# A change to a kernel

A Trainium2 kernel in Tile for eight cores. Each change is traced through the code before it is run; then its result is given, and at the end why.

## The kernel

This version passes the check below. Parts that the changes do not touch are left out, as marked.

~~~python
import concourse.bass as bass
import concourse.tile as tile
from concourse import mybir
from concourse.libnrt import get_dma_mask_from_physical, logical_to_physical_core_id
from concourse.kernels.custom_comms.mesh import tile_mesh_allgather_device
BF = mybir.dt.bfloat16
F32 = mybir.dt.float32
F16 = mybir.dt.float16
I32 = mybir.dt.int32
I16 = mybir.dt.int16
I8 = mybir.dt.int8
U32 = mybir.dt.uint32
ACT = mybir.ActivationFunctionType
ALU = mybir.AluOpType
AX = mybir.AxisListType
ET = mybir.EngineType
GROUPS = [list(range(8))]
KV = 77
SAFE = 128
def input_shard_spec():
    return {
        "x": (("core_a", "core_b"), "hbm", None),
        "ctx_768": (("core_a", "core_b"), None, None),
    }
def kernel(tc, ins, outs):
    nc = tc.nc
    out = outs[0]
    with (
        tc.sbuf_pool(name="const", bufs=1) as cp,
        tc.sbuf_pool(name="work", bufs=1) as wp,
        tc.sbuf_pool(name="rot", bufs=2) as rp,
        tc.psum_pool(name="psA", bufs=2) as pa,
        tc.psum_pool(name="psB", bufs=3) as pb,
        tc.psum_pool(name="psC", bufs=1) as pc,
    ):
        _body(tc, nc, ins, out, cp, wp, rp, pa, pb, pc)
def _body(tc, nc, ins, out, cp, wp, rp, pa, pb, pc):
    ins = {k: v[:] for k, v in ins.items()}
    V, S, G, T = nc.vector, nc.scalar, nc.gpsimd, nc.tensor
    def psA(dtype=F32, shape=None, name="psA"):
        return pa.tile(shape or [128, 2, 512], dtype, name=name, tag="A")
    def psB(dtype=F32, shape=None, name="psB"):
        return pb.tile(shape or [128, 512], dtype, name=name, tag="B")
    def psC(dtype=F32, shape=None, name="psC"):
        return pc.tile(shape or [128, 512], dtype, name=name, tag="C")
    def bg(n=4000):
        return tc.high_priority(offset=-n)
    def ct(shape, dtype, name):
        return cp.tile(shape, dtype, name=name)
    x_sb = ct([128, 4, 256], BF, "x_sb")
# ... lines 51 to 53 left out
    def wload(name, k, n, eng=nc.sync, nm=None, cols=None, tag=None):
        src = ins[name]
        p = src.shape[0] // k
        t = cp.tile([p, k, n], BF, name=nm or name, tag=tag or nm or name)
        s = src if cols is None else src[:, cols[0]:cols[1]]
        eng.dma_start(out=t[:], in_=s.rearrange("(k p) n -> p k n", p=p))
        return t
# ... lines 61 to 71 left out
    Wo0 = wload("L0_xattn_Wo", 2, 256)
    Wg = wload("L0_ffn_Wg", 2, 8)
    bb = ct([128, 3, 256], BF, "bb")
    for i, nm in enumerate(("L0_xattn_bo", "L1_xattn_b_out", "L1_ffn_b_out")):
# ... lines 76 to 78 left out
    Win = wload("L1_ffn_W_in", 2, 1024)
    Wout = wload("L1_ffn_W_out", 8, 256)
# ... lines 81 to 85 left out
    def load_experts(es):
        for e in es:
            if e % 2 == 0:
                load_experts.grp = cp.tile([128, 4, 2048], BF, name=f"mw{e}", tag=f"mw{e // 2}")
            grp = load_experts.grp
            w1 = grp[:, (e % 2) * 2, :].rearrange("p (k f) -> p k f", k=2)
            nc.sync.dma_start(out=w1, in_=ins["L0_ffn_W1"][e].rearrange("(k p) f -> p k f", p=128))
            w2 = grp[:, (e % 2) * 2 + 1, :].rearrange("p (k f) -> p k f", k=8)
            nc.sync.dma_start(out=w2, in_=ins["L0_ffn_W2"][e].rearrange("(k p) f -> p k f", p=128))
            W1.append(w1)
            W2.append(w2)
# ... lines 97 to 99 left out
    ident = ct([128, 128], BF, "ident")
    G.memset(ident[:], 0.0)
    G.affine_select(out=ident[:], in_=ident[:], compare_op=ALU.not_equal, fill=1.0, base=0,
                    pattern=[[-1, 128]], channel_multiplier=1)
    ident16 = ct([128, 128], F16, "ident16")
    G.memset(ident16[:], 0.0)
    G.affine_select(out=ident16[:], in_=ident16[:], compare_op=ALU.not_equal, fill=1.0, base=0,
                    pattern=[[-1, 128]], channel_multiplier=1)
# ... lines 108 to 115 left out
    G.affine_select(out=M0[:], in_=M0[:], compare_op=ALU.is_ge, fill=0.0, base=0,
                    pattern=[[-16, 8]], channel_multiplier=1)
    G.affine_select(out=M0[:], in_=M0[:], compare_op=ALU.is_ge, fill=0.0, base=15,
                    pattern=[[16, 8]], channel_multiplier=-1)
# ... lines 120 to 123 left out
    MV = ct([128, 10, 16], BF, "MV")
    G.memset(MV[:], 1.0)
    G.affine_select(out=MV[:], in_=MV[:], compare_op=ALU.is_ge, fill=0.0, base=0,
                    pattern=[[128, 10], [-77, 16]], channel_multiplier=1)
    G.affine_select(out=MV[:], in_=MV[:], compare_op=ALU.is_ge, fill=0.0, base=76,
                    pattern=[[-128, 10], [77, 16]], channel_multiplier=-1)
    U = ct([128, 128], BF, "U")
    G.memset(U[:], 1.0)
    G.affine_select(out=U[:], in_=U[:], compare_op=ALU.is_gt, fill=0.0, base=0,
                    pattern=[[1, 128]], channel_multiplier=-1)
# ... lines 134 to 138 left out
    G.tensor_copy(out=identf[:], in_=ident[:])
# ... lines 140 to 144 left out
    def ln_tiles(nm):
        return (wp.tile([128, 4, 6], F32, name=nm + "st"), wp.tile([128, 4, 2], F32, name=nm + "mv"),
                wp.tile([128, 4], F32, name=nm + "rs"), wp.tile([128, 4], F32, name=nm + "nm"))
    def ln_stats(src, tiles, c):
        st, mv = tiles[0:2]
        V.bn_stats(out=st[:, c, :], in_=src[:, c, :])
        V.bn_aggr(out=mv[:, c, :], in_=st[:, c, :])
    def ln_rs(tiles, lo, hi):
        st, mv, rs, nm = tiles
        S.activation(rs[:, lo:hi], mv[:, lo:hi, 1], ACT.Ln, bias=eps[:])
        S.activation(rs[:, lo:hi], rs[:, lo:hi], ACT.Exp, scale=-0.5)
        V.scalar_tensor_tensor(out=nm[:, lo:hi], in0=mv[:, lo:hi, 0], scalar=-1.0, in1=rs[:, lo:hi],
                               op0=ALU.mult, op1=ALU.mult)
    def ln_apply(src, dst, tiles, c, eng):
        st, mv, rs, nm = tiles
        if eng == "v":
            V.tensor_scalar(out=dst[:, c, :], in0=src[:, c, :], scalar1=mv[:, c, 0:1], scalar2=rs[:, c:c + 1],
                            op0=ALU.subtract, op1=ALU.mult)
        else:
            S.activation(dst[:, c, :], src[:, c, :], ACT.Identity, bias=nm[:, c:c + 1], scale=rs[:, c:c + 1])
    def groups(ns):
        out = []
        for i, n in enumerate(ns):
            if out and out[-1][2] == n:
                out[-1] = (out[-1][0], i + 1, n)
            else:
                out.append((i, i + 1, n))
        return out
    def cpy(eng, out, in_):
        if eng == "s":
            S.copy(out=out, in_=in_)
        else:
            V.tensor_copy(out=out, in_=in_)
    def transpose_half(dst, src, h, eng, bias=None):
        f16 = src.dtype == F16
        ps = psB(F16 if f16 else BF, [128, 2, 512])
        for c in range(2):
            for k in range(2):
                T.transpose(ps[:, k, c * 128:(c + 1) * 128], src[:, 2 * h + c, k * 128:(k + 1) * 128],
                            ident16[:] if f16 else ident[:])
        if bias is None:
            cpy(eng, dst[:, :, h * 256:(h + 1) * 256], ps[:, :, 0:256])
        else:
            V.tensor_scalar(out=dst[:, 0, h * 256:(h + 1) * 256], in0=ps[:, 0, 0:256], scalar1=bias[:, 0:1], scalar2=None,
                            op0=ALU.add)
            S.activation(dst[:, 1, h * 256:(h + 1) * 256], ps[:, 1, 0:256], ACT.Identity, bias=bias[:, 1:2])
    def regs(engines, src, mn, mxv):
        why = "sums of at most 512 tokens of this core"
        _, vals = nc.values_load_multi_w_load_instructions(
            src, engines=engines, min_val=mn, max_val=mxv, skip_runtime_bounds_check_because=why)
        return vals
    def flag(rec, nm):
        ok = wp.tile([128, 64], BF, name=nm + "ok")
        r2 = rec[:].rearrange("p c h -> p (c h)")
        V.tensor_scalar(out=ok[:], in0=r2, scalar1=1e-30, scalar2=None, op0=ALU.is_ge)
        V.scalar_tensor_tensor(out=ok[:], in0=r2, scalar=1e25, in1=ok[:], op0=ALU.is_le, op1=ALU.mult)
        ps = psB()
        T.matmul(ps[0:1, 0:64], lhsT=ones[:, 0:1], rhs=ok[:], start=True, stop=True)
        fl = wp.tile([1, 1], I32, name=nm + "fl")
        V.tensor_reduce(out=fl[:], in_=ps[0:1, 0:64], axis=AX.X, op=ALU.min)
        return fl
    def unsafe(fl):
        return regs([ET.PE, ET.Activation, ET.DVE], fl[0:1, 0:1], 0, 128)[0] < SAFE
    def softmax_rows(sf, halves):
        n = 16 // halves
        m = wp.tile([128, 16], F32, name="gmax")
# ... lines 211 to 217 left out
        pb_ = wp.tile([128, 1280], BF, name="gp", tag="b8a")
# ... lines 219 to 224 left out
    S.copy(out=ctxT[:], in_=psx[0:96, 0:256].rearrange("p (k c) -> p k c", k=2)[:, :, 0:KV])
    V.tensor_copy(out=cpad[:, :, 256:256 + KV], in_=psx[0:96, 0:256].rearrange("p (k c) -> p k c", k=2)[:, :, 0:KV])
# ... lines 227 to 229 left out
    V.tensor_copy(out=bT0[:], in_=psb[:, 0:8])
    bqT, bkT, bvT = bT0[:, 0:2], bT0[:, 2:4], bT0[:, 6:8]
    ln0 = ln_tiles("ln0")
    xn0 = wp.tile([128, 4, 256], F16, name="xn0", tag="u1")
    xT0 = wp.tile([128, 2, 512], F16, name="xT0", tag="u2")
# ... lines 235 to 241 left out
    for m in range(2):
        ps = psB()
        for k in range(2):
            T.matmul(ps[:, 0:KV], lhsT=Wk0[:, k, m * 128:(m + 1) * 128], rhs=ctxT[:, k, :], start=k == 0, stop=k == 1)
        kT = rp.tile([128, KV], F16, name="kT0")
        V.tensor_scalar(out=kT[:], in0=ps[:, 0:KV], scalar1=bkT[:, m:m + 1], scalar2=None, op0=ALU.add)
        (V, G)[m].tensor_tensor(out=kbd0[:, m, 0:616].rearrange("p (i c) -> p i c", c=KV),
                        in0=kT[:].unsqueeze(1).to_broadcast([128, 8, KV]),
                        in1=M0[:].unsqueeze(2).to_broadcast([128, 8, KV]), op=ALU.mult)
    qT0 = wp.tile([128, 2, 512], F16, name="qT0", tag="u3")
    for m in range(2):
        ps = psB()
# ... lines 254 to 259 left out
    PT0 = wp.tile([128, 10, 512], BF, name="PT0", tag="pt")
    for jj in range(5):
        ps = psA()
# ... lines 263 to 274 left out
        ps = psB()
# ... lines 276 to 285 left out
    tg = ct([128, 4], F32, "tg")
# ... lines 287 to 289 left out
    V.tensor_scalar(out=tg[:], in0=tg[:], scalar1=1.0, scalar2=None, op0=ALU.add)
    V.reciprocal(tg[:], tg[:])
    V.tensor_scalar(out=tg[:], in0=tg[:], scalar1=-2.0, scalar2=1.0, op0=ALU.mult, op1=ALU.add)
    xTr = wp.tile([128, 2, 512], BF, name="xTr", tag="u5")
    for k in range(2):
        ps = psC(BF, [128, 1024])
# ... lines 296 to 298 left out
    ps = psC()
# ... lines 300 to 302 left out
    wgs = ct([128, 2, 2, 8], BF, "wgs")
    V.scalar_tensor_tensor(out=wgf[:], in0=ps[:, 0:8].unsqueeze(1).to_broadcast([128, 2, 8]), scalar=-1.0 / 256.0,
                           in1=Wg[:], op0=ALU.mult, op1=ALU.add)
    V.tensor_copy(out=wgs[:, :, 0, :], in_=wgf[:])
    V.tensor_tensor(out=wgs[:, :, 1, :], in0=wgf[:], in1=wgs[:, :, 0, :], op=ALU.subtract)
    boB = ct([128, 2, 128], BF, "boB")
    V.tensor_copy(out=boB[:], in_=bT0[:, 4:6].unsqueeze(2).to_broadcast([128, 2, 128]))
    woT = ct([128, 2, 256], BF, "woT")
    ps = psC(BF, [128, 1024])
    for k in range(2):
        for m in range(2):
            T.transpose(ps[:, k * 256 + m * 128:k * 256 + (m + 1) * 128], Wo0[:, m, k * 128:(k + 1) * 128], ident[:])
    cpy("v", woT[:], ps[:, 0:512].rearrange("p (k n) -> p k n", k=2))
    ps = psC()
    for m in range(2):
        for i, (k, s) in enumerate([(0, 0), (0, 1), (1, 0), (1, 1)]):
            T.matmul(ps[:, m * 8:(m + 1) * 8], lhsT=woT[:, k, m * 128:(m + 1) * 128], rhs=wgs[:, k, s, :],
                     start=i == 0, stop=i == 3)
    for i, (k, s) in enumerate([(0, 0), (0, 1), (1, 0), (1, 1)]):
        T.matmul(ps[:, 16:24], lhsT=boB[:, k, :], rhs=wgs[:, k, s, :], start=i == 0, stop=i == 3)
    wwf = ct([128, 2, 8], F32, "wwf")
    wws = ct([128, 2, 2, 8], BF, "wws")
    V.tensor_scalar(out=wwf[:], in0=ps[:, 0:16].rearrange("p (m e) -> p m e", m=2), scalar1=tg[:, 0:1], scalar2=None,
                    op0=ALU.mult)
    V.tensor_copy(out=wws[:, :, 0, :], in_=wwf[:])
    V.tensor_tensor(out=wws[:, :, 1, :], in0=wwf[:], in1=wws[:, :, 0, :], op=ALU.subtract)
    blog = ct([128, 8], F32, "blog")
    V.tensor_scalar(out=blog[:], in0=ps[:, 16:24], scalar1=tg[:, 0:1], scalar2=None, op0=ALU.mult)
    tgb = ct([128, 3, 256], F32, "tgb")
    for i, g in enumerate((0, 1, 3)):
        G.tensor_scalar(out=tgb[:, i, :], in0=bb[:, i, :], scalar1=tg[:, g:g + 1], scalar2=None, op0=ALU.mult)
    on0 = wp.tile([128, 4, 256], F16, name="on0", tag="u4")
    oT0 = wp.tile([128, 2, 512], F16, name="oT0", tag="u6")
    x1 = wp.tile([128, 4, 256], F32, name="x1", tag="f1")
    for c in range(4):
        G.tensor_tensor(out=x1[:, c, :], in0=x_sb[:, c, :], in1=tgb[:, 0, :], op=ALU.add)
    xh1 = wp.tile([128, 4, 256], BF, name="xh1")
    ln1 = ln_tiles("ln1")
    xTs = wp.tile([128, 2, 1280], BF, name="xTs")
    G.memset(xTs[:, :, 1024:1280], 0.0)
    rec0 = wp.tile([128, 4, 16], F32, name="rec0")
    def pv0(c):
        ps = psB()
        for m in range(2):
            for j in range(5):
                h0, h1 = hr0[j]
                T.matmul(ps[:, m * 136 + h0 * 17:m * 136 + (h1 + 1) * 17], lhsT=PT0[:, m * 5 + j, c * 128:(c + 1) * 128],
                         rhs=Vbd0[:, m * 5 + j, 0:h1 - h0 + 1, :].rearrange("p i d -> p (i d)"),
                         start=m + j == 0, stop=m * 5 + j == 9, skip_group_check=True)
        pv = ps[:, 0:272].rearrange("p (h d) -> p h d", d=17)
        rec = rec0[:, c, :]
        V.reciprocal(rec, pv[:, :, 16])
        V.tensor_tensor(out=on0[:, c, :].rearrange("p (h d) -> p h d", d=16), in0=pv[:, :, 0:16],
                        in1=rec.unsqueeze(2).to_broadcast([128, 16, 16]), op=ALU.mult)
    lg = wp.tile([128, 4, 8], F32, name="lg")
    mx = wp.tile([128, 4, 8], F32, name="mx")
    ix = wp.tile([128, 4, 8], U32, name="ix")
    ixf = wp.tile([128, 4, 2], F32, name="ixf")
    oh = wp.tile([128, 2, 4, 2, 8], BF, name="oh")
    sel = wp.tile([128, 2, 4, 8], BF, name="sel")
    sp = wp.tile([128, 4, 2, 8], F32, name="sp")
    sl = wp.tile([128, 4, 2], F32, name="sl")
    tots = wp.tile([128, 2, 4, 8], F32, name="tots")
    def wo0(c):
        ps = psB()
        for k in range(2):
            T.matmul(ps[:, 0:256], lhsT=oT0[:, k, c * 128:(c + 1) * 128], rhs=Wo0[:, k, :], start=k == 0, stop=k == 1)
        V.scalar_tensor_tensor(out=x1[:, c, :], in0=ps[:, 0:256], scalar=tg[:, 0:1], in1=x1[:, c, :],
                               op0=ALU.mult, op1=ALU.add)
        ln_stats(x1, ln1, c)
    fl0 = []
    def route(flagged):
        for c in range(4):
            pv0(c)
            if flagged and c == 3:
                fl0.append(flag(rec0, "f0"))
            if c % 2:
                transpose_half(oT0, on0, c // 2, None, bvT)
        psl = psB()
        for c in range(4):
            ck = slice(c * 128, (c + 1) * 128)
            lst = [(xTr[:, k, ck], wgs[:, k, s, :]) for k in range(2) for s in range(2)]
            lst += [(oT0[:, k, ck], wws[:, k, s, :]) for k in range(2) for s in range(2)]
            for i, (l, r) in enumerate(lst):
                T.matmul(psl[:, c * 8:c * 8 + 8], lhsT=l, rhs=r, start=i == 0, stop=i == len(lst) - 1)
        V.tensor_tensor(out=lg[:], in0=psl[:, 0:32].rearrange("p (c e) -> p c e", e=8),
                        in1=blog[:].unsqueeze(1).to_broadcast([128, 4, 8]), op=ALU.add)
        for c in range(4):
            V.max(out=mx[:, c, :], in_=lg[:, c, :])
        for c in range(4):
            V.max_index(out=ix[:, c, :], in_max=mx[:, c, :], in_values=lg[:, c, :])
        V.tensor_copy(out=ixf[:], in_=ix[:, :, 0:2])
        for i, op in enumerate((ALU.is_equal, ALU.is_gt)):
            V.tensor_tensor(out=oh[:, i], in0=iota8[:].unsqueeze(1).unsqueeze(1).to_broadcast([128, 4, 2, 8]),
                            in1=ixf[:].unsqueeze(3).to_broadcast([128, 4, 2, 8]), op=op)
        V.tensor_tensor(out=sel[:], in0=oh[:, :, :, 0, :], in1=oh[:, :, :, 1, :], op=ALU.add)
        psp = psB()
        T.matmul(psp[:, 0:32], lhsT=U[:], rhs=sel[:, 0].rearrange("p c e -> p (c e)"), start=True, stop=False)
        T.matmul(psp[:, 0:32], lhsT=ones[:], rhs=sel[:, 1].rearrange("p c e -> p (c e)"), start=False, stop=True)
        T.matmul(psp[:, 32:96], lhsT=ones[:], rhs=sel[:].rearrange("p i c e -> p (i c e)"), start=True, stop=True)
        for c in range(4):
            wo0(c)
            if c % 2:
                ln_rs(ln1, c - 1, c + 1)
        V.tensor_tensor(out=sp[:], in0=oh[:, 0], in1=psp[:, 0:32].rearrange("p (c e) -> p c e", e=8).unsqueeze(2)
                        .to_broadcast([128, 4, 2, 8]), op=ALU.mult)
        V.tensor_reduce(out=sl[:], in_=sp[:], axis=AX.X, op=ALU.add)
        S.copy(out=tots[:], in_=psp[:, 32:96].rearrange("p (i c e) -> p i c e", i=2, c=4))
    route(True)
    wqT = cp.tile([128, 8, 256], BF, name="wqT", tag="wqT")
    ps = psA(BF, [128, 2048])
    for i in range(8):
        for k in range(2):
            T.transpose(ps[:, i * 256 + k * 128:i * 256 + (k + 1) * 128], Wq1[:, k, i * 128:(i + 1) * 128], ident[:])
    for hf in range(2):
        S.copy(out=wqT[:, hf * 4:(hf + 1) * 4, :], in_=ps[:, hf * 1024:(hf + 1) * 1024].rearrange("p (i d) -> p i d", i=4))
    kT1 = wp.tile([128, 8, KV], BF, name="kT1")
    ps = psA()
    for m in range(8):
        for k in range(2):
            T.matmul(ps[:, m // 4, (m % 4) * 128:(m % 4) * 128 + KV], lhsT=Wkv1[:, k, m * 128:(m + 1) * 128],
                     rhs=ctxT[:, k, :], start=k == 0, stop=k == 1)
    S.copy(out=kT1[:], in_=ps[:].rearrange("p a (i c) -> p (a i) c", i=4)[:, :, 0:KV])
    QK = ct([128, 2, 1280], BF, "QK")
    G.memset(QK[:, :, 1232:1280], 0.0)
    for k in range(2):
        for i0, n in ((0, 6), (6, 2)):
            ps = psA()
            for par in range(2):
                b = par * 64
                for i in range(n):
                    T.matmul(ps[:, par, i * KV:(i + 1) * KV], lhsT=wqT[b:b + 64, i0 + i, k * 128:(k + 1) * 128],
                             rhs=kT1[b:b + 64, i0 + i, :], start=True, stop=True)
            S.copy(out=QK[:, k, 0:1232].rearrange("p (i s c) -> p s i c", s=2, c=KV)[:, :, i0:i0 + n, :],
                   in_=ps[:, :, 0:n * KV].rearrange("p s (i c) -> p s i c", c=KV))
    Vbd1 = ct([128, 10, 3, 64], BF, "Vbd1")
# ... lines 439 to 441 left out
    for j0 in range(0, 10, 4):
        ps = psA(F32, [128, 4, 256])
        j1 = min(10, j0 + 4)
        for j in range(j0, j1):
            h0, h1 = hr[j]
            for h in range(h0, h1 + 1):
                o = 256 + 128 * j - KV * h
                for k in range(2):
                    T.matmul(ps[:, j - j0, (h - h0) * 64:(h - h0 + 1) * 64], lhsT=cpad[:, k, o:o + 128],
                             rhs=Wkv1[:, k, 1024 + h * 64:1024 + (h + 1) * 64], start=k == 0, stop=k == 1)
        for lo, hi, n in groups([hr[j][1] - hr[j][0] + 1 for j in range(j0, j1)]):
            S.copy(out=Vbd1[:, j0 + lo:j0 + hi, 0:n, :],
                   in_=ps[:, lo:hi, 0:n * 64].rearrange("p j (i d) -> p j i d", d=64))
    wiT = cp.tile([128, 8, 256], BF, name="wiT", tag="wiT")
    ps = psA(BF, [128, 2048])
    for f in range(8):
        for k in range(2):
            T.transpose(ps[:, f * 256 + k * 128:f * 256 + (k + 1) * 128], Win[:, k, f * 128:(f + 1) * 128], ident[:])
    for hf in range(2):
        S.copy(out=wiT[:, hf * 4:(hf + 1) * 4, :], in_=ps[:, hf * 1024:(hf + 1) * 1024].rearrange("p (f d) -> p f d", f=4))
    with tc.If(unsafe(fl0[0])):
        for c in range(4):
            sf = wp.tile([128, 1280], F32, name="gs", tag="b8c")
            for m in range(2):
                ps = psA()
                for a in range(2):
                    T.matmul(ps[:, a, 0:308], lhsT=qT0[:, m, c * 128:(c + 1) * 128], rhs=kbd0[:, m, a * 308:(a + 1) * 308],
                             start=True, stop=True)
                V.tensor_scalar(out=sf[:, m * 640:m * 640 + 616].rearrange("p (a n) -> p a n", a=2), in0=ps[:, :, 0:308],
                                scalar1=1e4, scalar2=-1e4, op0=ALU.min, op1=ALU.max)
            pb_ = softmax_rows(sf, 2)
            ps = psA(BF, [128, 2048])
            for j in range(10):
                T.transpose(ps[:, j * 128:(j + 1) * 128], pb_[:, j * 128:(j + 1) * 128], ident[:])
            V.tensor_copy(out=PT0[:, :, c * 128:(c + 1) * 128], in_=ps[:, 0:1280].rearrange("p (j t) -> p j t", j=10))
            V.tensor_tensor(out=x1[:, c, :], in0=x_sb[:, c, :], in1=tgb[:, 0, :], op=ALU.add)
        route(False)
    oif = wp.tile([128, 8, 8], F32, name="oif")
    oi = wp.tile([128, 72], I32, name="oi")
    cntf = wp.tile([128, 8], F32, name="cntf")
    V.tensor_copy(out=oif[:, :, 0:4], in_=tots[:, 1].rearrange("p c e -> p e c"))
    V.memset(oif[:, :, 4], 0.0)
    for c in range(3):
        V.tensor_tensor(out=oif[:, :, 5 + c], in0=oif[:, :, 4 + c], in1=tots[:, 0, c, :], op=ALU.add)
    V.tensor_tensor(out=cntf[:], in0=oif[:, :, 7], in1=tots[:, 0, 3, :], op=ALU.add)
    V.tensor_scalar(out=oi[:, 64:72], in0=cntf[:], scalar1=1.0, scalar2=None, op0=ALU.max)
    V.tensor_copy(out=oi[:, 0:64], in_=oif[:].rearrange("p e i -> p (e i)"))
    Pm = wp.tile([128, 4, 256], BF, name="Pm", tag="u1")
    for c in range(4):
        E = V
        B = rp.tile([128, 256], BF, name="PB")
        E.tensor_scalar(out=Pm[:, c, :], in0=iotas[:], scalar1=sl[:, c, 0:1], scalar2=None, op0=ALU.is_equal)
        E.tensor_scalar(out=B[:], in0=iotas[:], scalar1=sl[:, c, 1:2], scalar2=None, op0=ALU.is_equal)
        E.tensor_tensor(out=Pm[:, c, :], in0=Pm[:, c, :], in1=B[:], op=ALU.add)
    for c in range(4):
        ln_apply(x1, xh1, ln1, c, "ssss"[c])
    for c in range(4):
        ps = psB()
        for d in range(2):
            T.matmul(ps[:, d * 256:(d + 1) * 256], lhsT=xh1[:, c, d * 128:(d + 1) * 128], rhs=Pm[:, c, :],
                     start=True, stop=True)
        cpy("ssss"[c], xTs[:, :, c * 256:(c + 1) * 256], ps[:].rearrange("p (d s) -> p d s", d=2))
    with bg(1000):
        psb = psC(BF, [128, 1024])
        T.transpose(psb[:, 0:88], bst[:], ident[0:88, 0:88])
        bT = ct([128, 88], F32, "bT")
        V.tensor_copy(out=bT[:], in_=psb[:, 0:88])
    cnt_pe = regs([ET.PE], oi[0:1, 64:72], 1, 512)
    cnt_act = regs([ET.Activation], oi[0:1, 64:72], 1, 512)
    cnt_v = regs([ET.DVE], oi[0:1, 64:72], 1, 512)
    yTs = wp.tile([128, 2, 1664], BF, name="yTs", tag="pt")
    yTe = [wp.tile([128, 2, 512 + 128], BF, name=f"yTe{i}", tag=f"y{i}") for i in range(2)]
    xes = [cp.tile([128, 2, 512 + 128], BF, name=f"xe{i}", tag=("kbd0", "Vbd0")[i]) for i in range(2)]
    for t in yTe:
        G.memset(t[:], 0.0)
    hTs = {}
    def begin(e):
        sp_, sa_, sv_ = T.shape_register(e), S.shape_register(e), V.shape_register(e)
        T.move_shape([sp_], [[(1, cnt_pe[e])]])
        S.move_shape([sa_], [[(1, cnt_act[e])]])
        V.move_shape([sv_], [[(1, cnt_v[e])]])
        xe = xes[e % 2]
        off = regs([ET.Pool], oi[0:1, e * 8:e * 8 + 8], 0, 384)
        for c in range(4):
            G.tensor_copy(out=xe[:, :, bass.ds(off[4 + c], 128)], in_=xTs[:, :, bass.ds(off[c] + c * 256, 128)])
        hT = wp.tile([128, 8, 512], BF, name="hTe", tag="b8c" if e % 2 == 0 else "b8a")
        return dict(e=e, sp=sp_, sa=sa_, sv=sv_, xe=xe, hT=hT)
    def ffn1(st, f):
        e = st["e"]
        ps = psB()
        for k in range(2):
            T.matmul(ps[:].shape_from_register(st["sp"]), lhsT=W1[e][:, k, f * 128:(f + 1) * 128],
                     rhs=st["xe"][:, k, 0:512].shape_from_register(st["sp"]), start=k == 0, stop=k == 1)
        return S.activation(st["hT"][:, f, :].shape_from_register(st["sa"]), ps[:].shape_from_register(st["sa"]),
                            ACT.Gelu_apprx_tanh, bias=b1T[:, e * 8 + f:e * 8 + f + 1])
    def ffn2(st, f):
        e = st["e"]
        if f == 0:
            st["ps"] = psA()
        for d in range(2):
            T.matmul(st["ps"][:, d, :].shape_from_register(st["sp"]), lhsT=W2[e][:, f, d * 128:(d + 1) * 128],
                     rhs=st["hT"][:, f, :].shape_from_register(st["sp"]), start=f == 0, stop=f == 7)
    def finish(st):
        e, ps = st["e"], st["ps"]
        off = regs([ET.DVE], oi[0:1, e * 8:e * 8 + 8], 0, 384)
        ye = yTe[e % 2]
        for d in range(2):
            V.tensor_scalar(out=ye[:, d, 0:512].shape_from_register(st["sv"]),
                            in0=ps[:, d, :].shape_from_register(st["sv"]),
                            scalar1=b2T[:, e * 2 + d:e * 2 + d + 1], scalar2=None, op0=ALU.add)
        for c in range(4):
            V.tensor_copy(out=yTs[:, :, bass.ds(off[c] + c * 384, 128)], in_=ye[:, :, bass.ds(off[4 + c], 128)])
    b1T, b2T, binT = bT[:, 0:64], bT[:, 64:80], bT[:, 80:88]
    def row_scales(w, nm):
        am = ct([128, 8], F32, nm + "am")
        for f in range(8):
            V.tensor_reduce(out=am[:, f:f + 1], in_=w[:, f, :], axis=AX.X, op=ALU.max, apply_absolute_value=True)
        V.tensor_scalar(out=am[:], in0=am[:], scalar1=1e-8, scalar2=None, op0=ALU.max)
        sc = ct([128, 8], F32, nm + "sc")
        V.reciprocal(sc[:], am[:])
        V.tensor_scalar(out=sc[:], in0=sc[:], scalar1=127.0, scalar2=None, op0=ALU.mult)
        iv = ct([128, 8], F32, nm + "iv")
        V.tensor_scalar(out=iv[:], in0=am[:], scalar1=1.0 / 127.0, scalar2=None, op0=ALU.mult)
        return sc, iv
    wis, wii = row_scales(wiT, "wi")
    wos, woi = row_scales(Wout, "wo")
    wiq8 = ct([128, 8, 256], I8, "wiq8")
    for f in range(8):
        V.tensor_scalar(out=wiq8[:, f, :], in0=wiT[:, f, :], scalar1=wis[:, f:f + 1], scalar2=None, op0=ALU.mult)
    gt = wp.tile([128, 4, 2], F32, name="gt")
    V.tensor_tensor(out=gt[:], in0=mx[:, :, 0:2], in1=ln1[2][:].unsqueeze(2).to_broadcast([128, 4, 2]), op=ALU.mult)
    S.activation(gt[:], gt[:], ACT.Exp, scale=-1.0)
    V.tensor_scalar(out=gt[:], in0=gt[:], scalar1=1.0, scalar2=None, op0=ALU.add)
    V.reciprocal(gt[:], gt[:])
    wiq = cp.tile([128, 8, 256], BF, name="wiq", tag="wqT")
    woq8 = ct([128, 8, 256], I8, "woq8")
    woq = Wout
    WinQ = Win
    PgT = wp.tile([128, 4, 2, 128], BF, name="PgT", tag="u3")
    def aside(e):
        if e in (1, 2):
            hf = e - 1
            V.tensor_copy(out=wiq[:, hf * 4:(hf + 1) * 4, :], in_=wiq8[:, hf * 4:(hf + 1) * 4, :])
        if e in (3, 4):
            k = e - 3
            ps = psC(BF, [128, 1024])
            for f in range(8):
                T.transpose(ps[:, f * 128:(f + 1) * 128], wiq[:, f, k * 128:(k + 1) * 128], ident[:])
            for hf in range(2):
                V.tensor_copy(out=WinQ[:, k, hf * 512:(hf + 1) * 512], in_=ps[:, hf * 512:(hf + 1) * 512])
        if e in (1, 2, 5, 6):
            c = e - 1 if e < 3 else e - 3
            A = rp.tile([128, 256], BF, name="Pg")
            B = rp.tile([128, 256], BF, name="PB")
            V.tensor_scalar(out=A[:], in0=iotas[:], scalar1=sl[:, c, 0:1], scalar2=gt[:, c, 0:1], op0=ALU.is_equal, op1=ALU.mult)
            V.tensor_scalar(out=B[:], in0=iotas[:], scalar1=sl[:, c, 1:2], scalar2=gt[:, c, 1:2], op0=ALU.is_equal, op1=ALU.mult)
            V.tensor_tensor(out=A[:], in0=A[:], in1=B[:], op=ALU.add)
            ps = psC(BF, [128, 1024])
            for j in range(2):
                T.transpose(ps[:, j * 128:(j + 1) * 128], A[:, j * 128:(j + 1) * 128], ident[:])
            V.tensor_copy(out=PgT[:, c, :, :], in_=ps[:, 0:256].rearrange("p (j t) -> p j t", j=2))
        if e == 7:
            for f in range(8):
                G.tensor_tensor(out=woq8[:, f, :], in0=Wout[:, f, :], in1=wos[:, f:f + 1].to_broadcast([128, 256]), op=ALU.mult)
                G.tensor_tensor(out=woq[:, f, :], in0=woq8[:, f, :], in1=woi[:, f:f + 1].to_broadcast([128, 256]), op=ALU.mult)
    prev = None
    for e in range(9):
        cur = begin(e) if e < 8 else None
        for f in range(8):
            if cur:
# ... lines 612 to 617 left out
        prev = cur
    x2 = x1
    xn2 = wp.tile([128, 4, 256], BF, name="xn2", tag="u1")
    xT2 = wp.tile([128, 2, 512], BF, name="xT2", tag="u2")
    ln2 = ln_tiles("ln2")
    oT1 = cp.tile([128, 4, 8, 128], BF, name="oT1", tag="mw1")
    on1 = cp.tile([128, 4, 1024], BF, name="on1", tag="mw3")
    x3 = wp.tile([128, 4, 256], F32, name="x3", tag="xTs")
    rec1 = wp.tile([128, 4, 16], F32, name="rec1")
    xn3 = wp.tile([128, 4, 256], BF, name="xn3", tag="u4")
    xT3 = wp.tile([128, 2, 512], BF, name="xT3", tag="u6")
    ln3 = ln_tiles("ln3")
    am4 = wp.tile([128, 4], F32, name="am4")
    with tc.issue_after(last_gelu.ins):
        S.preload_act_table_set("natural_log_exp_and_others")
    def combine(c):
        ps = psB(BF, [128, 2, 512])
        for j in range(2):
            for d in range(2):
                T.transpose(ps[:, j, d * 128:(d + 1) * 128],
                            yTs[:, d, c * 384 + j * 128:c * 384 + (j + 1) * 128], ident[:])
        ys = rp.tile([128, 2, 256], BF, name="ys")
        cpy("svsv"[c], ys[:], ps[:, :, 0:256])
        return ys
    def combine2(c, ys):
        po = psB()
        for j in range(2):
            T.matmul(po[:, 0:256], lhsT=PgT[:, c, j, :], rhs=ys[:, j, :], start=j == 0, stop=j == 1)
        V.scalar_tensor_tensor(out=x2[:, c, :], in0=po[:, 0:256], scalar=tg[:, 2:3], in1=x1[:, c, :],
                               op0=ALU.mult, op1=ALU.add)
        ln_stats(x2, ln2, c)
    PT1s = {}
    def scores1(c):
        PT1 = rp.tile([128, 10, 128], BF, name="PT1")
        ps = psA(F32, [128, 8, 128])
        ps2 = psB()
        for j in range(10):
            o = ps[:, j, :] if j < 8 else ps2[:, (j - 8) * 128:(j - 7) * 128]
            for k in range(2):
                T.matmul(o, lhsT=QK[:, k, j * 128:(j + 1) * 128], rhs=xT2[:, k, c * 128:(c + 1) * 128],
                         start=k == 0, stop=k == 1)
        S.activation(PT1[:, 0:8, :], ps[:], ACT.Exp, scale=0.125)
        S.activation(PT1[:, 8:10, :], ps2[:, 0:256].rearrange("p (j t) -> p j t", j=2), ACT.Exp, scale=0.125)
        PT1s[c] = PT1
    def pv1(c):
        PT1 = PT1s[c]
        ps = psA()
        pd = psC()
        parts = []
        for j in range(10):
            h0, h1 = hr[j]
            for b in range(2):
                lo, hi = max(h0, 8 * b), min(h1, 8 * b + 7)
                if lo <= hi:
                    parts.append((j, b, lo, hi, h0))
        for b in range(2):
            pp = [p for p in parts if p[1] == b]
            for i, (j, _, lo, hi, h0) in enumerate(pp):
                T.matmul(ps[:, b, (lo - 8 * b) * 64:(hi + 1 - 8 * b) * 64], lhsT=PT1[:, j, :],
                         rhs=Vbd1[:, j, lo - h0:hi + 1 - h0, :].rearrange("p i d -> p (i d)"),
                         start=i == 0, stop=i == len(pp) - 1, skip_group_check=True)
        for j in range(10):
            h0, h1 = hr[j]
            T.matmul(pd[:, h0:h1 + 1], lhsT=PT1[:, j, :], rhs=MV[:, j, h0:h1 + 1],
                     start=j == 0, stop=j == 9, skip_group_check=True)
        rec = rec1[:, c, :]
        V.reciprocal(rec, pd[:, 0:16])
        V.tensor_tensor(out=on1[:, c, :].rearrange("p (h d) -> p h d", d=64),
                        in0=ps[:].rearrange("p b (h d) -> p (b h) d", d=64),
                        in1=rec.unsqueeze(2).to_broadcast([128, 16, 64]), op=ALU.mult)
    def tr1(c):
        pt = psB(BF, [128, 1024])
        for m in range(8):
            T.transpose(pt[:, m * 128:(m + 1) * 128], on1[:, c, m * 128:(m + 1) * 128], ident[:])
        S.copy(out=oT1[:, c, :, :], in_=pt[:].rearrange("p (m t) -> p m t", m=8))
    def wo1(c):
        po = psB()
        for m in range(8):
            T.matmul(po[:, 0:256], lhsT=oT1[:, c, m, :], rhs=Wo1[:, m, :], start=m == 0, stop=m == 7)
        V.scalar_tensor_tensor(out=x3[:, c, :], in0=po[:, 0:256], scalar=tg[:, 1:2], in1=x2[:, c, :],
                               op0=ALU.mult, op1=ALU.add)
        ln_stats(x3, ln3, c)
        ln_rs(ln3, c, c + 1)
        ln_apply(x3, xn3, ln3, c, "svsv"[c])
        V.tensor_reduce(out=am4[:, c:c + 1], in_=xn3[:, c, :], axis=AX.X, op=ALU.max, apply_absolute_value=True)
    ysl = [combine(0), combine(1)]
    for c in range(4):
        combine2(c, ysl[c])
        if c + 2 < 4:
            ysl.append(combine(c + 2))
    for h in range(2):
        ln_rs(ln2, 2 * h, 2 * h + 2)
        for c in (2 * h, 2 * h + 1):
            ln_apply(x2, xn2, ln2, c, "sv"[c % 2])
        transpose_half(xT2, xn2, h, "vs"[h])
    for c in range(4):
        G.tensor_tensor(out=x2[:, c, :], in0=x2[:, c, :], in1=tgb[:, 1, :], op=ALU.add)
    scores1(0)
    scores1(1)
    pv1(0)
    scores1(2)
    tr1(0)
    pv1(1)
    wo1(0)
    scores1(3)
    tr1(1)
# ... lines 724 to 731 left out
    with tc.If(unsafe(fl1)):
        for c in range(4):
            sf = wp.tile([128, 1280], F32, name="gs", tag="b8c")
            for lo, hi in ((0, 1024), (1024, 1232)):
                ps = psA()
                for a in range(lo, hi, 512):
                    n = min(512, hi - a)
# ... lines 739 to 743 left out
            pb_ = softmax_rows(sf, 1)
            ps = psA(BF, [128, 2048])
            for j in range(10):
                T.transpose(ps[:, j * 128:(j + 1) * 128], pb_[:, j * 128:(j + 1) * 128], ident[:])
            PT1 = rp.tile([128, 10, 128], BF, name="PT1")
            V.tensor_copy(out=PT1[:], in_=ps[:, 0:1280].rearrange("p (j t) -> p j t", j=10))
            PT1s[c] = PT1
            pv1(c)
            tr1(c)
            wo1(c)
    def chip_max(col, nm):
        ps = psB()
        T.transpose(ps[0:1, 0:128], col, identf[:])
        mine = wp.tile([1, 8], F32, name=nm + "mine")
        V.tensor_reduce(out=mine[:, 0:1], in_=ps[0:1, 0:128], axis=AX.X, op=ALU.max)
        V.tensor_copy(out=mine[:, 1:8], in_=mine[:, 0:1].to_broadcast([1, 7]))
        every = wp.tile([1, 8, 8], F32, name=nm + "every")
        tile_mesh_allgather_device(tc, every[:], mine[:], "R p f -> S p R f", replica_groups=GROUPS)
        gm = wp.tile([1, 1], F32, name=nm + "gm")
        V.tensor_reduce(out=gm[:], in_=every[:], axis=AX.XY, op=ALU.max)
        V.tensor_scalar(out=gm[:], in0=gm[:], scalar1=1e-8, scalar2=None, op0=ALU.max)
        ps = psB()
        T.matmul(ps[:, 0:1], lhsT=onesf[:], rhs=gm[:], start=True, stop=True)
        am = wp.tile([128, 1], F32, name=nm + "am")
        V.tensor_copy(out=am[:], in_=ps[:, 0:1])
        sc = wp.tile([128, 1], F32, name=nm + "sc")
        V.reciprocal(sc[:], am[:])
        V.tensor_scalar(out=sc[:], in0=sc[:], scalar1=32767.0, scalar2=None, op0=ALU.mult)
        iv = wp.tile([128, 1], F32, name=nm + "iv")
        V.tensor_scalar(out=iv[:], in0=am[:], scalar1=1.0 / 32767.0, scalar2=None, op0=ALU.mult)
        return sc, iv
    amc = wp.tile([128, 1], F32, name="amc")
    V.tensor_reduce(out=amc[:], in_=am4[:], axis=AX.X, op=ALU.max)
    sx, sxi = chip_max(amc[:], "cx")
    for h in range(2):
        transpose_half(xT3, xn3, h, "sv"[h])
    xq16 = wp.tile([128, 2, 512], I16, name="xq16", tag="u3")
    xq = wp.tile([128, 2, 512], BF, name="xq", tag="u5")
    for k in range(2):
        V.tensor_scalar(out=xq16[:, k, :], in0=xT3[:, k, :], scalar1=sx[:], scalar2=None, op0=ALU.mult)
        V.tensor_copy(out=xq[:, k, :], in_=xq16[:, k, :])
    gsc = wp.tile([128, 8], F32, name="gsc")
    V.tensor_scalar(out=gsc[:], in0=wii[:], scalar1=sxi[:], scalar2=None, op0=ALU.mult)
    hh = cp.tile([128, 16, 512], BF, name="hh", tag="mw2")
    hid, hq = hh[:, 0:8, :], hh[:, 8:16, :]
    hm = wp.tile([128, 8], F32, name="hm")
    for f in range(8):
        ps = psB()
        for k in range(2):
            T.matmul(ps[:], lhsT=WinQ[:, k, f * 128:(f + 1) * 128], rhs=xq[:, k, :], start=k == 0, stop=k == 1)
        S.activation(hid[:, f, :], ps[:], ACT.Gelu, bias=binT[:, f:f + 1], scale=gsc[:, f:f + 1])
        V.tensor_reduce(out=hm[:, f:f + 1], in_=hid[:, f, :], axis=AX.X, op=ALU.max, apply_absolute_value=True)
    hmc = wp.tile([128, 1], F32, name="hmc")
    V.tensor_reduce(out=hmc[:], in_=hm[:], axis=AX.X, op=ALU.max)
    sh, shi = chip_max(hmc[:], "ch")
    x3b = x3
    for c in range(4):
        G.tensor_tensor(out=x3b[:, c, :], in0=x3[:, c, :], in1=tgb[:, 2, :], op=ALU.add)
    tgh = wp.tile([128, 1], F32, name="tgh")
    V.tensor_tensor(out=tgh[:], in0=tg[:, 3:4], in1=shi[:], op=ALU.mult)
    hq16 = wp.tile([128, 8, 512], I16, name="hq16", tag="b8c")
    for c in range(4):
        ck = slice(c * 128, (c + 1) * 128)
        V.tensor_scalar(out=hq16[:, :, ck], in0=hid[:, :, ck], scalar1=sh[:], scalar2=None, op0=ALU.mult)
        cpy("vsvs"[c], hq[:, :, ck], hq16[:, :, ck])
    every = cp.tile([128, 4, 7, 256], BF, name="every", tag="mw0")
    G.memset(every[:], 0.0)
    fin = wp.tile([128, 4, 256], BF, name="fin", tag="u4")
    for c in range(4):
        ps = psB()
        for f in range(8):
            T.matmul(ps[:, 0:256], lhsT=hq[:, f, c * 128:(c + 1) * 128], rhs=woq[:, f, :], start=f == 0, stop=f == 7)
        V.scalar_tensor_tensor(out=fin[:, c, :], in0=ps[:, 0:256], scalar=tgh[:], in1=x3b[:, c, :],
                               op0=ALU.mult, op1=ALU.add)
    with tc.collective(replica_groups=GROUPS, shared_outs=[every[:]], sems=4) as cc:
        for arm in tc.SwitchCoreId([ET.Pool], n=128):
            base = arm.logical - arm.logical % 8
            dst = logical_to_physical_core_id(base, arm.node_id_4, trn_type="TRN2")
            if arm.logical != base:
                mask = get_dma_mask_from_physical(int(arm) % 128, dst % 128)
                for c in range(4):
                    cc.remote_dma(every[:, c, arm.logical - base - 1, :], fin[:, c, :], remote_sem=cc.sems[c],
                                  pid=dst % 8, routing_id=arm.pa.rid, dma_engine_mask=mask)
            else:
                cc.wait_entry_barrier(synchronizes=[every[:]])
                inc = 0
                for q in range(1, 8):
                    src = logical_to_physical_core_id(base + q, arm.node_id_4, trn_type="TRN2")
                    inc += get_dma_mask_from_physical(src % 128, dst % 128).bit_count()
                for c in range(4):
                    cc.wait_inc(cc.sems[c], inc, acquire=[every[:, c]])
    ov = out[:].rearrange("b s d -> (b s) d").rearrange("(r p c) d -> p r c d", r=8, c=4)
    for c in range(4):
        if c == 3:
            nc.scalar.dma_start(out=ov[:, 0], in_=fin[:])
        nc.sync.dma_start(out=ov[:, 1:8, c, :], in_=every[:, c])
~~~

## The check

Each version is built for the chip and then run in the instruction-level simulator with its race detector on. The run must end, and the outputs must be finite and agree with the reference within bounds. A version can fail by a data race, a semaphore race, a deadlock, NaN or inf, wrong values, a read of memory that it has not written, or a refusal by the build. The simulator fills memory that was never written with NaN and refuses most reads of bytes that still belong to an earlier tile. Tile gives a tile its slot at its first write; tiles of one tag take their slots in the order in which the code first writes them, while other ready work may be reordered; a deadlock over slots is found when the kernel is built.

## Change 1, to the kernel above

~~~diff
--- before.py
+++ after.py
@@ -329,13 +329,15 @@
     blog = ct([128, 8], F32, "blog")
     V.tensor_scalar(out=blog[:], in0=ps[:, 16:24], scalar1=tg[:, 0:1], scalar2=None, op0=ALU.mult)
     tgb = ct([128, 3, 256], F32, "tgb")
-    for i, g in enumerate((0, 1, 3)):
+    tgb0 = ct([128, 256], F16, "tgb0")
+    G.tensor_scalar(out=tgb0[:], in0=bb[:, 0, :], scalar1=tg[:, 0:1], scalar2=None, op0=ALU.mult)
+    for i, g in ((1, 1), (2, 3)):
         G.tensor_scalar(out=tgb[:, i, :], in0=bb[:, i, :], scalar1=tg[:, g:g + 1], scalar2=None, op0=ALU.mult)
     on0 = wp.tile([128, 4, 256], F16, name="on0", tag="u4")
     oT0 = wp.tile([128, 2, 512], F16, name="oT0", tag="u6")
     x1 = wp.tile([128, 4, 256], F32, name="x1", tag="f1")
-    for c in range(4):
-        G.tensor_tensor(out=x1[:, c, :], in0=x_sb[:, c, :], in1=tgb[:, 0, :], op=ALU.add)
+    wos0 = wp.tile([128, 2, 256], F16, name="wos0")
+    G.tensor_scalar(out=wos0[:], in0=Wo0[:], scalar1=tg[:, 0:1], scalar2=None, op0=ALU.mult)
     xh1 = wp.tile([128, 4, 256], BF, name="xh1")
     ln1 = ln_tiles("ln1")
     xTs = wp.tile([128, 2, 1280], BF, name="xTs")
@@ -363,13 +365,15 @@
     sp = wp.tile([128, 4, 2, 8], F32, name="sp")
     sl = wp.tile([128, 4, 2], F32, name="sl")
     tots = wp.tile([128, 2, 4, 8], F32, name="tots")
+    x1p = []
     def wo0(c):
-        ps = psB()
+        ps = x1p[c // 2][:, c % 2 * 256:c % 2 * 256 + 256]
+        T.matmul(ps, lhsT=ident[:], rhs=x_sb[:, c, :], start=True, stop=False)
+        T.matmul(ps, lhsT=ident[:], rhs=tgb0[:], start=False, stop=False)
         for k in range(2):
-            T.matmul(ps[:, 0:256], lhsT=oT0[:, k, c * 128:(c + 1) * 128], rhs=Wo0[:, k, :], start=k == 0, stop=k == 1)
-        V.scalar_tensor_tensor(out=x1[:, c, :], in0=ps[:, 0:256], scalar=tg[:, 0:1], in1=x1[:, c, :],
-                               op0=ALU.mult, op1=ALU.add)
-        ln_stats(x1, ln1, c)
+            T.matmul(ps, lhsT=oT0[:, k, c * 128:(c + 1) * 128], rhs=wos0[:, k, :], start=False, stop=k == 1)
+        V.bn_stats(out=ln1[0][:, c, :], in_=ps)
+        V.bn_aggr(out=ln1[1][:, c, :], in_=ln1[0][:, c, :])
     fl0 = []
     def route(flagged):
         for c in range(4):
@@ -385,6 +389,8 @@
             lst += [(oT0[:, k, ck], wws[:, k, s, :]) for k in range(2) for s in range(2)]
             for i, (l, r) in enumerate(lst):
                 T.matmul(psl[:, c * 8:c * 8 + 8], lhsT=l, rhs=r, start=i == 0, stop=i == len(lst) - 1)
+        if flagged:
+            x1p.extend([psB(name="x1p0"), psB(name="x1p1")])
         V.tensor_tensor(out=lg[:], in0=psl[:, 0:32].rearrange("p (c e) -> p c e", e=8),
                         in1=blog[:].unsqueeze(1).to_broadcast([128, 4, 8]), op=ALU.add)
         for c in range(4):
@@ -452,13 +458,6 @@
         for lo, hi, n in groups([hr[j][1] - hr[j][0] + 1 for j in range(j0, j1)]):
             S.copy(out=Vbd1[:, j0 + lo:j0 + hi, 0:n, :],
                    in_=ps[:, lo:hi, 0:n * 64].rearrange("p j (i d) -> p j i d", d=64))
-    wiT = cp.tile([128, 8, 256], BF, name="wiT", tag="wiT")
-    ps = psA(BF, [128, 2048])
-    for f in range(8):
-        for k in range(2):
-            T.transpose(ps[:, f * 256 + k * 128:f * 256 + (k + 1) * 128], Win[:, k, f * 128:(f + 1) * 128], ident[:])
-    for hf in range(2):
-        S.copy(out=wiT[:, hf * 4:(hf + 1) * 4, :], in_=ps[:, hf * 1024:(hf + 1) * 1024].rearrange("p (f d) -> p f d", f=4))
     with tc.If(unsafe(fl0[0])):
         for c in range(4):
             sf = wp.tile([128, 1280], F32, name="gs", tag="b8c")
@@ -474,8 +473,14 @@
             for j in range(10):
                 T.transpose(ps[:, j * 128:(j + 1) * 128], pb_[:, j * 128:(j + 1) * 128], ident[:])
             V.tensor_copy(out=PT0[:, :, c * 128:(c + 1) * 128], in_=ps[:, 0:1280].rearrange("p (j t) -> p j t", j=10))
-            V.tensor_tensor(out=x1[:, c, :], in0=x_sb[:, c, :], in1=tgb[:, 0, :], op=ALU.add)
         route(False)
+    gt = wp.tile([128, 4, 2], F32, name="gt")
+    V.tensor_tensor(out=gt[:], in0=mx[:, :, 0:2], in1=ln1[2][:].unsqueeze(2).to_broadcast([128, 4, 2]), op=ALU.mult)
+    gte = S.activation(gt[:], gt[:], ACT.Exp, scale=-1.0)
+    with tc.issue_after(gte.ins):
+        S.preload_act_table_set("gelu_apprx_tanh_and_others")
+    V.tensor_scalar(out=gt[:], in0=gt[:], scalar1=1.0, scalar2=None, op0=ALU.add)
+    V.reciprocal(gt[:], gt[:])
     oif = wp.tile([128, 8, 8], F32, name="oif")
     oi = wp.tile([128, 72], I32, name="oi")
     cntf = wp.tile([128, 8], F32, name="cntf")
@@ -494,13 +499,17 @@
         E.tensor_scalar(out=B[:], in0=iotas[:], scalar1=sl[:, c, 1:2], scalar2=None, op0=ALU.is_equal)
         E.tensor_tensor(out=Pm[:, c, :], in0=Pm[:, c, :], in1=B[:], op=ALU.add)
     for c in range(4):
-        ln_apply(x1, xh1, ln1, c, "ssss"[c])
-    for c in range(4):
-        ps = psB()
-        for d in range(2):
-            T.matmul(ps[:, d * 256:(d + 1) * 256], lhsT=xh1[:, c, d * 128:(d + 1) * 128], rhs=Pm[:, c, :],
-                     start=True, stop=True)
-        cpy("ssss"[c], xTs[:, :, c * 256:(c + 1) * 256], ps[:].rearrange("p (d s) -> p d s", d=2))
+        S.activation(xh1[:, c, :], x1p[c // 2][:, c % 2 * 256:c % 2 * 256 + 256], ACT.Identity, bias=ln1[3][:, c:c + 1],
+                     scale=ln1[2][:, c:c + 1])
+    for h in range(2):
+        ps = psA()
+        for c in (2 * h, 2 * h + 1):
+            for d in range(2):
+                T.matmul(ps[:, c % 2, d * 256:(d + 1) * 256], lhsT=xh1[:, c, d * 128:(d + 1) * 128], rhs=Pm[:, c, :],
+                         start=True, stop=True)
+            cpy("ssvv"[c], xTs[:, :, c * 256:(c + 1) * 256], ps[:, c % 2, :].rearrange("p (d s) -> p d s", d=2))
+    for h in range(2):
+        cpy("sv"[h], x1[:, 2 * h:2 * h + 2, :], x1p[h][:].rearrange("p (c d) -> p c d", c=2))
     with bg(1000):
         psb = psC(BF, [128, 1024])
         T.transpose(psb[:, 0:88], bst[:], ident[0:88, 0:88])
@@ -521,9 +530,9 @@
         S.move_shape([sa_], [[(1, cnt_act[e])]])
         V.move_shape([sv_], [[(1, cnt_v[e])]])
         xe = xes[e % 2]
-        off = regs([ET.Pool], oi[0:1, e * 8:e * 8 + 8], 0, 384)
-        for c in range(4):
-            G.tensor_copy(out=xe[:, :, bass.ds(off[4 + c], 128)], in_=xTs[:, :, bass.ds(off[c] + c * 256, 128)])
+        off = regs([ET.Pool if e else ET.DVE], oi[0:1, e * 8:e * 8 + 8], 0, 384)
+        for c in range(4):
+            (G if e else V).tensor_copy(out=xe[:, :, bass.ds(off[4 + c], 128)], in_=xTs[:, :, bass.ds(off[c] + c * 256, 128)])
         hT = wp.tile([128, 8, 512], BF, name="hTe", tag="b8c" if e % 2 == 0 else "b8a")
         return dict(e=e, sp=sp_, sa=sa_, sv=sv_, xe=xe, hT=hT)
     def ffn1(st, f):
@@ -552,45 +561,55 @@
         for c in range(4):
             V.tensor_copy(out=yTs[:, :, bass.ds(off[c] + c * 384, 128)], in_=ye[:, :, bass.ds(off[4 + c], 128)])
     b1T, b2T, binT = bT[:, 0:64], bT[:, 64:80], bT[:, 80:88]
-    def row_scales(w, nm):
-        am = ct([128, 8], F32, nm + "am")
-        for f in range(8):
-            V.tensor_reduce(out=am[:, f:f + 1], in_=w[:, f, :], axis=AX.X, op=ALU.max, apply_absolute_value=True)
-        V.tensor_scalar(out=am[:], in0=am[:], scalar1=1e-8, scalar2=None, op0=ALU.max)
-        sc = ct([128, 8], F32, nm + "sc")
-        V.reciprocal(sc[:], am[:])
-        V.tensor_scalar(out=sc[:], in0=sc[:], scalar1=127.0, scalar2=None, op0=ALU.mult)
-        iv = ct([128, 8], F32, nm + "iv")
-        V.tensor_scalar(out=iv[:], in0=am[:], scalar1=1.0 / 127.0, scalar2=None, op0=ALU.mult)
-        return sc, iv
-    wis, wii = row_scales(wiT, "wi")
-    wos, woi = row_scales(Wout, "wo")
+    def scale_tiles(nm):
+        return ct([128, 8], F32, nm + "sc"), ct([128, 8], F32, nm + "iv")
+    def scales(sc, iv):
+        V.tensor_scalar(out=iv, in0=iv, scalar1=1e-8, scalar2=None, op0=ALU.max)
+        V.reciprocal(sc, iv)
+        V.tensor_scalar(out=sc, in0=sc, scalar1=127.0, scalar2=None, op0=ALU.mult)
+        V.tensor_scalar(out=iv, in0=iv, scalar1=1.0 / 127.0, scalar2=None, op0=ALU.mult)
+    wos, woi = scale_tiles("wo")
+    wis, wii = scale_tiles("wi")
     wiq8 = ct([128, 8, 256], I8, "wiq8")
-    for f in range(8):
-        V.tensor_scalar(out=wiq8[:, f, :], in0=wiT[:, f, :], scalar1=wis[:, f:f + 1], scalar2=None, op0=ALU.mult)
-    gt = wp.tile([128, 4, 2], F32, name="gt")
-    V.tensor_tensor(out=gt[:], in0=mx[:, :, 0:2], in1=ln1[2][:].unsqueeze(2).to_broadcast([128, 4, 2]), op=ALU.mult)
-    S.activation(gt[:], gt[:], ACT.Exp, scale=-1.0)
-    V.tensor_scalar(out=gt[:], in0=gt[:], scalar1=1.0, scalar2=None, op0=ALU.add)
-    V.reciprocal(gt[:], gt[:])
+    def wi_part(hf):
+        ps = psC(BF, [128, 4, 256])
+        fs = slice(hf * 4, (hf + 1) * 4)
+        for f in range(4):
+            for k in range(2):
+                T.transpose(ps[:, f, k * 128:(k + 1) * 128], Win[:, k, (hf * 4 + f) * 128:(hf * 4 + f + 1) * 128], ident[:])
+        for f in range(4):
+            V.tensor_reduce(out=wii[:, hf * 4 + f:hf * 4 + f + 1], in_=ps[:, f, :], axis=AX.X, op=ALU.max,
+                            apply_absolute_value=True)
+        scales(wis[:, fs], wii[:, fs])
+        for f in range(4):
+            V.tensor_scalar(out=wiq8[:, hf * 4 + f, :], in0=ps[:, f, :], scalar1=wis[:, hf * 4 + f:hf * 4 + f + 1],
+                            scalar2=None, op0=ALU.mult)
+    def wo_part(hf):
+        fs = slice(hf * 4, (hf + 1) * 4)
+        for f in range(hf * 4, hf * 4 + 4):
+            V.tensor_reduce(out=woi[:, f:f + 1], in_=Wout[:, f, :], axis=AX.X, op=ALU.max, apply_absolute_value=True)
+        scales(wos[:, fs], woi[:, fs])
     wiq = cp.tile([128, 8, 256], BF, name="wiq", tag="wqT")
     woq8 = ct([128, 8, 256], I8, "woq8")
     woq = Wout
     WinQ = Win
     PgT = wp.tile([128, 4, 2, 128], BF, name="PgT", tag="u3")
     def aside(e):
-        if e in (1, 2):
-            hf = e - 1
+        if e in (0, 2):
+            wi_part(e // 2)
+        if e in (1, 3):
+            wo_part(e // 2)
+            hf = e // 2
             V.tensor_copy(out=wiq[:, hf * 4:(hf + 1) * 4, :], in_=wiq8[:, hf * 4:(hf + 1) * 4, :])
-        if e in (3, 4):
-            k = e - 3
+        if e in (4, 5):
+            k = e - 4
             ps = psC(BF, [128, 1024])
             for f in range(8):
                 T.transpose(ps[:, f * 128:(f + 1) * 128], wiq[:, f, k * 128:(k + 1) * 128], ident[:])
             for hf in range(2):
                 V.tensor_copy(out=WinQ[:, k, hf * 512:(hf + 1) * 512], in_=ps[:, hf * 512:(hf + 1) * 512])
-        if e in (1, 2, 5, 6):
-            c = e - 1 if e < 3 else e - 3
+        if e in (4, 5, 6, 7):
+            c = e - 4
             A = rp.tile([128, 256], BF, name="Pg")
             B = rp.tile([128, 256], BF, name="PB")
             V.tensor_scalar(out=A[:], in0=iotas[:], scalar1=sl[:, c, 0:1], scalar2=gt[:, c, 0:1], op0=ALU.is_equal, op1=ALU.mult)
@@ -711,7 +730,11 @@
             ln_apply(x2, xn2, ln2, c, "sv"[c % 2])
         transpose_half(xT2, xn2, h, "vs"[h])
     for c in range(4):
-        G.tensor_tensor(out=x2[:, c, :], in0=x2[:, c, :], in1=tgb[:, 1, :], op=ALU.add)
+        last_add = G.tensor_tensor(out=x2[:, c, :], in0=x2[:, c, :], in1=tgb[:, 1, :], op=ALU.add)
+    every = cp.tile([128, 4, 7, 256], BF, name="every", tag="mw0")
+    for c in range(4):
+        with tc.issue_after(last_add.ins):
+            G.memset(every[:, c], 0.0)
     scores1(0)
     scores1(1)
     pv1(0)
@@ -751,6 +774,7 @@
             pv1(c)
             tr1(c)
             wo1(c)
+    S.preload_act_table_set("gelu_and_others")
     def chip_max(col, nm):
         ps = psB()
         T.transpose(ps[0:1, 0:128], col, identf[:])
@@ -806,8 +830,6 @@
         ck = slice(c * 128, (c + 1) * 128)
         V.tensor_scalar(out=hq16[:, :, ck], in0=hid[:, :, ck], scalar1=sh[:], scalar2=None, op0=ALU.mult)
         cpy("vsvs"[c], hq[:, :, ck], hq16[:, :, ck])
-    every = cp.tile([128, 4, 7, 256], BF, name="every", tag="mw0")
-    G.memset(every[:], 0.0)
     fin = wp.tile([128, 4, 256], BF, name="fin", tag="u4")
     for c in range(4):
         ps = psB()
~~~

### Trace

1. Hunks in order.
 - tgb slot 0 is replaced by `tgb0` (F16). The x1 pre-add is dropped, and `wos0` = Wo0·tg (F16) is added on GpSimd.
 - `wo0` accumulates into `x1p` (two tag B tiles, two chunks each), and bn_stats reads PSUM.
 - The `x1p` tiles are created in `route(True)`.
 - `wiT` and its transposes are removed, and so is the x1 add in the If.
 - `gt` moves up, followed by a table preload.
 - xh1 is read from x1p, xTs goes through tag A, and x1 is copied out late.
 - `begin(0)` runs on DVE.
 - Row scales become `wi_part`, with tag C, and `wo_part`. The aside schedule is shifted.
 - The `every` memset moves up (tag mw0), and a gelu preload is added.

2. tgb0 and wos0. `G.tensor_scalar(out=wos0[:], in0=Wo0[:], scalar1=tg[:, 0:1]...)` reads SBUF and writes SBUF, so GpSimd is legal. Does anything printed still read `tgb[:, 0, :]`? Its two readers were the removed x1 adds. Later reads use indices 1 and 2, written by `for i, g in ((1, 1), (2, 3))`. F16 keeps more mantissa than the BF weight it replaces, and x enters through a BF identity, so the product is exact. The sum x + tg·bo + oT0·(tg·Wo) equals the old value up to about 2^-11 on the small terms. Mixed BF by F16 operands occur in `ident × tgb0`; the existing product `oT0 (F16) × wws (BF)` already mixes these two formats in one matmul. Values agree.

3. Accumulation bits in x1p. A [128,512] F32 tile is 2048 bytes, one bank. x1p[0] holds chunk 0 in columns 0-255 and chunk 1 in 256-511. Does chunk 1's `start=True` destroy chunk 0? The Trainium skill's PSUM page says the first-matmul flag clears bits over the whole bank, not data, and that only a group still open is harmed. Chunk 0 issues ident·x (start), ident·tgb0, k=0, k=1 (stop) before chunk 1's start; these target one tile on one engine, whose matmuls complete in program order. Could chunk 1's start be lifted over chunk 0's k matmuls while wos0 is late? Two TensorE accesses to one bank keep queue order under Tile, so the group closes first. Chunk 3 in x1p[1] is the same.

4. Bank conflict: bn_stats of chunk 0 on DVE reads the bank while PE starts chunk 1 in it. Tile serializes two engines on one bank of one tensor, so PE waits. The copies `cpy("sv"[h], ...)` touch different tiles, hence different banks.

5. Tag B slots, three of them. First writes run: pv0 tiles and transposes, with the flag tile before the last transpose, then psl, psp, x1p0, x1p1. Although `x1p.extend` stands before psp, the slot comes at the first write, after psp. At x1p1 the holders are psp, x1p0 and x1p1, and psl was freed by the lg add. psp is freed by sp and the tots copy, neither of which needs another B slot. Does the If starve? `route(False)` has one slot: pv0(0) is written then read by reciprocal and multiply, then pv0(1), the transpose tile, and so on to psl and psp, each released by its readers before the next is needed. Its wo0 rewrites the same x1p tiles with a fresh start. softmax_rows is partly left out and any B use there is not visible. After the If, xTs uses tag A, so no B tile is needed until x1p is copied; ffn1 then takes the free slot, then the others. No cycle shows.

6. xTs in A: `ps[:, c % 2, d * 256:...]` gives chunk 0 bank 0, chunk 1 bank 1; each matmul writes 256 columns within a bank. PSUM in total: A 2×2, B 3, C 1, that is 8 banks, unchanged.

7. x1's first write is now `cpy` from x1p after the If. Readers before that? ln_stats and ln_apply of x1 are replaced; combine2 reads x1 later, and all four chunks are filled by h=0 (0,1) and h=1 (2,3). ln1[0], [1] get written in wo0; ln_rs writes [2], [3] before xh1 reads them.

8. gt reads mx and ln1[2], both final after the If. The preload follows the Exp through `issue_after(gte.ins)`. Identity and Copy after it are filler present in every set, as the Trainium skill's ScalarE page has it, and a load precedes any function that needs one. The later "gelu_and_others" preload has only speed at stake for the same reason.

9. begin(0): registers come from ET.DVE and `V.tensor_copy` uses them; engines agree. Chunk c writes 128 columns at off[4+c], in order c=0..3 on one engine with overlap; each overlap is a write after a write on one tile, which Tile orders. The last start is at most 384 (512 columns, under 640). The matmul reads only cnt columns, at least 1, always covered. xe0 is next written by Pool at e=2, a tracked hazard on the tile.

10. aside. e=0: wi_part(0) transposes Win columns 0-511 into psC (4×256×2 = 2048 bytes, one bank), reduces into wii[0:4], makes scales and wiq8[0:4]. e=1: wo_part(0), wiq[0:4]. e=2: wi_part(1), entries 4-7. e=3: `e // 2` is 1, wo_part(1), wiq[4:8]. e=4 and 5: transposes of the whole wiq overwrite Win[:,0], then Win[:,1], after all Win reads. e=7: woq uses wos and woi, whole. PgT chunks 0-3 come at e=4..7, with gt ready. Is aside(0) called? The calling lines 612 to 617 are left out; a call limited to later e would leave wii[0:4] unwritten. That stays unseen. Every operand of wi_part is legal: DVE reads PSUM BF and writes SBUF.

11. Tag C with one buffer: bT's tile is written before wi_part(0)'s, and its only reader is the DVE copy, which needs nothing from the aside. In e=4 the two C tiles follow one another, each drained by its copies. No circular wait.

12. every: 4×7×256×2 = 14336 bytes in mw0, a 16384-byte slot of experts 0 and 1. Their last matmuls precede, so the release is available. The memset per c covers all four. Other mw tags are separate, and chip_max's `every` is a local name. The receiver still passes `cc.wait_entry_barrier(synchronizes=[every[:]])`, and the memset is earlier than before. Space shrinks: wiT's 4 KiB leaves, about 1.5 KiB arrives.

13. Weighing: no printed line yields a certain fault. The riskiest new access is the long-held x1p pair in a three-slot tag with two groups per bank; it is closed by the one remaining slot being used serially, and by each group stopping before the next start. The doubt left is the unseen aside call for e=0. The forecast is a pass.

Verdict before the run: it passes the check (chance of passing: 77 in 100).

### Result

The version passed the check.

## Why change 1 passed

A near version read memory that it had not written, or went out of bounds:

~~~text
concourse.bass_interp.WorkerFailure: Worker process crashed during simulation: 2 (exit code 1), 3 (exit code 1), 4 (exit code 1), 5 (exit code 1), 6 (exit code 1), 8 (exit code 1)
Worker 2 raised RuntimeError: Attempt to read data for sbuf tensor every_2996 (id: 205) accessed memory that's potentially conflicting with
- mw0_150 (line 89, id: 21)
(The other workers' errors are in this exception's `raised`, and on stderr.)
~~~

From that version to this one:

~~~diff
--- before.py
+++ after.py
@@ -477,6 +477,7 @@
     gt = wp.tile([128, 4, 2], F32, name="gt")
     V.tensor_tensor(out=gt[:], in0=mx[:, :, 0:2], in1=ln1[2][:].unsqueeze(2).to_broadcast([128, 4, 2]), op=ALU.mult)
-    S.activation(gt[:], gt[:], ACT.Exp, scale=-1.0)
-    S.preload_act_table_set("gelu_apprx_tanh_and_others")
+    gte = S.activation(gt[:], gt[:], ACT.Exp, scale=-1.0)
+    with tc.issue_after(gte.ins):
+        S.preload_act_table_set("gelu_apprx_tanh_and_others")
     V.tensor_scalar(out=gt[:], in0=gt[:], scalar1=1.0, scalar2=None, op0=ALU.add)
     V.reciprocal(gt[:], gt[:])
@@ -730,5 +731,9 @@
         transpose_half(xT2, xn2, h, "vs"[h])
     for c in range(4):
-        G.tensor_tensor(out=x2[:, c, :], in0=x2[:, c, :], in1=tgb[:, 1, :], op=ALU.add)
+        last_add = G.tensor_tensor(out=x2[:, c, :], in0=x2[:, c, :], in1=tgb[:, 1, :], op=ALU.add)
+    every = cp.tile([128, 4, 7, 256], BF, name="every", tag="mw0")
+    for c in range(4):
+        with tc.issue_after(last_add.ins):
+            G.memset(every[:, c], 0.0)
     scores1(0)
     scores1(1)
@@ -826,5 +831,4 @@
         V.tensor_scalar(out=hq16[:, :, ck], in0=hid[:, :, ck], scalar1=sh[:], scalar2=None, op0=ALU.mult)
         cpy("vsvs"[c], hq[:, :, ck], hq16[:, :, ck])
-    every = cp.tile([128, 4, 7, 256], BF, name="every", tag="mw0")
     fin = wp.tile([128, 4, 256], BF, name="fin", tag="u4")
     for c in range(4):
~~~

The easiest place to break was `every`, tagged "mw0", the slot that first holds the expert weights `mw0`. On the core where `arm.logical == base`, the peers' sends fill `every[:, c, arm.logical - base - 1, :]`. The loop with `nc.sync.dma_start(out=ov[:, 1:8, c, :], in_=every[:, c])` stands after the arms, so every core reads its own `every`. Tile gives the slot at the tile's first write. In this version that write is local: `G.memset(every[:, c], 0.0)` for c = 0 to 3, which covers all of `every` and comes before `with tc.collective(replica_groups=GROUPS, shared_outs=[every[:]], sems=4)`.

The near version creates `every` with no memset at all. Its message says a read of `every_2996` met memory "potentially conflicting with" `mw0_150`: the bytes still counted as the earlier tile's. The failing workers are 2, 3, 4, 5, 6 and 8. On the seven sending cores nothing has written `every`, neither a local instruction nor a peer, yet the final loop reads it there; the message does not name the instruction. The rule is the simulator's refusal of bytes that belong to an earlier tile.

The differing lines also place the memset behind `last_add` with `issue_after` and tie the preload to `gte.ins`; these order work on one engine and do not bear on the message. The x1p accumulation holds as well: each chunk's group stops before the next starts in its bank.

On a chip. No chip run of this version is shown, and a pass in the simulator leaves that open.

The trace in hindsight. The forecast was right. Step 12 decided it, "The memset per c covers all four", yet step 13 ranked the x1p pair as riskiest instead of this memset.

Step 12's "about 1.5 KiB arrives" holds: `tgb0` is 512 bytes and `wos0` 1024, and the scale tiles lose the two "am" tiles of 32 bytes each, so 1.5 KiB minus 64 bytes, and the 4096 bytes of `wiT` leave. 

Steps 5 and 10 rested on left-out lines: softmax_rows and the calls of `aside`. The pass settles that `aside(0)` fills `wii[0:4]` in time and that the If does not starve tag B. Whether the F16 rounding is near its bound is not run.

To carry over. When a tile that peers fill remotely takes over the tag of an earlier tile and is also read on cores that receive nothing, check that some local write to all of it, such as a memset, still stands before the collective on those cores.
